# Weight loads split into groups with staged start-up, and gating, result and store moved one step later with reordered engine steps

A Trainium2 kernel in raw Bass, reviewed for correctness before it was run.

## The reference

~~~python
import numpy as np
import jax
import jax.numpy as jnp
def _softmax(x, axis=-1):
    return jax.nn.softmax(x, axis=axis)
def _gelu(x):
    return jax.nn.gelu(x, approximate=True)
def _silu(x):
    return jax.nn.silu(x)
def _sigmoid(x):
    return jax.nn.sigmoid(x)
def _layernorm(x, axis=-1, eps=1e-05):
    m = jnp.mean(x, axis=axis, keepdims=True)
    v = jnp.var(x, axis=axis, keepdims=True)
    return (x - m) / jnp.sqrt(v + eps)
def _scatter_add(tgt, idx, src, axis=0):
    return tgt.at[idx].add(src)
def _segment_sum(src, seg, n):
    return jax.ops.segment_sum(src, seg, n)
kernel_name = 'mk_audio_tower_d1_tok_aud1d1024_r4_9935ac'
def setup_inputs(seed: int=0):
    np.random.seed(seed)
    _w = jnp.asarray
    def _rec_inputs():
        import jax
        import jax.numpy as jnp
        _rk = jax.random.key(seed)
        x = -0.000392918 + 0.999932 * jax.random.normal(jax.random.fold_in(_rk, 1), (64, 4000), jnp.float32)
        return x
    x = _rec_inputs()
    def _L0_tok_setup():
        import jax, jax.numpy as jnp
        import numpy as np
        FRAME_SIZE = 256
        HOP_LENGTH = 64
        HIDDEN_DIM = 256
        BATCH = 32
        SIGNAL_LEN = 131072
        key = jax.random.key(seed)
        k1, k2 = jax.random.split(key)
        audio = jax.random.normal(k1, (BATCH, SIGNAL_LEN), dtype=jnp.float32)
        W = jax.random.normal(k2, (FRAME_SIZE, HIDDEN_DIM), dtype=jnp.float32) * 0.02
        b = jnp.zeros((HIDDEN_DIM,), dtype=jnp.float32)
        return {'audio': audio, 'W': W, 'b': b}
    _L0_tok_all = _L0_tok_setup()
    _L0_tok_in = {k: v for k, v in _L0_tok_all.items() if k in ('W', 'b')}
    del _L0_tok_all
    def _L0_attn_setup():
        import jax, jax.numpy as jnp
        import numpy as np
        from math import sqrt
        EMBED = 256
        HEADS = 16
        key = jax.random.key(seed)
        k1, k2, k3, k4, k5 = jax.random.split(key, 5)
        x = jax.random.normal(k1, (2, 512, EMBED), dtype=jnp.float32)
        s = 1.0 / sqrt(EMBED)
        W_qkv = jax.random.normal(k2, (EMBED, 3 * EMBED), dtype=jnp.float32) * s
        b_qkv = jax.random.normal(k3, (3 * EMBED,), dtype=jnp.float32) * 0.01
        W_out = jax.random.normal(k4, (EMBED, EMBED), dtype=jnp.float32) * s
        b_out = jax.random.normal(k5, (EMBED,), dtype=jnp.float32) * 0.01
        return {'x': x, 'W_qkv': W_qkv, 'b_qkv': b_qkv, 'W_out': W_out, 'b_out': b_out}
    _L0_attn_all = _L0_attn_setup()
    _L0_attn_in = {k: v for k, v in _L0_attn_all.items() if k in ('W_qkv', 'b_qkv', 'W_out', 'b_out')}
    del _L0_attn_all
    def _L0_ffn_setup():
        import jax, jax.numpy as jnp
        import numpy as np
        EXPERT_NUM = 8
        CAPACITY = 100
        key = jax.random.key(seed)
        k1, k2, k3 = jax.random.split(key, 3)
        B, S, H, E = (8, 512, 256, EXPERT_NUM)
        x = jax.random.normal(k1, (B, S, H), dtype=jnp.float32)
        w_gate = jax.random.normal(k2, (H, E), dtype=jnp.float32) * 0.02
        w_expert = jax.random.normal(k3, (H, H), dtype=jnp.float32) * 0.02
        b_expert = jnp.zeros((H,), dtype=jnp.float32)
        return {'x': x, 'w_gate': w_gate, 'w_expert': w_expert, 'b_expert': b_expert}
    _L0_ffn_all = _L0_ffn_setup()
    _L0_ffn_in = {k: v for k, v in _L0_ffn_all.items() if k in ('w_gate', 'w_expert', 'b_expert')}
    del _L0_ffn_all
    return {'x': x, 'L0_tok_W': _L0_tok_in['W'], 'L0_tok_b': _L0_tok_in['b'], 'L0_attn_W_qkv': _L0_attn_in['W_qkv'], 'L0_attn_b_qkv': _L0_attn_in['b_qkv'], 'L0_attn_W_out': _L0_attn_in['W_out'], 'L0_attn_b_out': _L0_attn_in['b_out'], 'L0_ffn_w_gate': _L0_ffn_in['w_gate'], 'L0_ffn_w_expert': _L0_ffn_in['w_expert'], 'L0_ffn_b_expert': _L0_ffn_in['b_expert']}
def reference(x, L0_tok_W, L0_tok_b, L0_attn_W_qkv, L0_attn_b_qkv, L0_attn_W_out, L0_attn_b_out, L0_ffn_w_gate, L0_ffn_w_expert, L0_ffn_b_expert):
    import jax
    import jax.numpy as jnp
    def _L0_tok_ref(audio, W, b):
        import jax, jax.numpy as jnp
        import numpy as np
        FRAME_SIZE = 256
        HOP_LENGTH = 64
        HIDDEN_DIM = 256
        BATCH = 32
        SIGNAL_LEN = 131072
        signal_length = audio.shape[1]
        num_frames = (signal_length - FRAME_SIZE) // HOP_LENGTH + 1
        indices = jnp.arange(FRAME_SIZE)[None, :] + jnp.arange(num_frames)[:, None] * HOP_LENGTH
        frames = audio[:, indices]
        window = jnp.hanning(FRAME_SIZE).astype(audio.dtype)
        frames = frames * window[None, None, :]
        out = jnp.einsum('bnf,fh->bnh', frames, W) + b
        return out
    def _L0_attn_ref(x, W_qkv, b_qkv, W_out, b_out):
        import jax, jax.numpy as jnp
        import numpy as np
        from math import sqrt
        EMBED = 256
        HEADS = 16
        B, N, E = x.shape
        H = HEADS
        d = E // H
        qkv = x @ W_qkv + b_qkv
        q, k, v = jnp.split(qkv, 3, axis=2)
        q = q.reshape(B, N, H, d)
        k = k.reshape(B, N, H, d)
        v = v.reshape(B, N, H, d)
        energy = jnp.einsum('bqhe,bkhe->bqhk', q, k)
        attn = jax.nn.softmax(energy, axis=-1) / sqrt(E)
        out = jnp.einsum('bihv,bvhd->bihd', attn, v)
        out = out.reshape(B, N, E)
        return out @ W_out + b_out
    def _L0_ffn_ref(x, w_gate, w_expert, b_expert):
        import jax, jax.numpy as jnp
        import numpy as np
        EXPERT_NUM = 8
        CAPACITY = 100
        B, S, H = x.shape
        E, C = (EXPERT_NUM, CAPACITY)
        hs = x.reshape(-1, H)
        logits = hs @ w_gate
        probs = jax.nn.softmax(logits, axis=1)
        best = jnp.argmax(probs, axis=1)
        mask = jax.nn.one_hot(best, E, dtype=jnp.int32)
        gate = jnp.sum(probs * mask.astype(probs.dtype), axis=1)
        locations = jnp.cumsum(mask, axis=0) - 1
        mask = mask * (locations < C).astype(jnp.int32)
        loc_sum = jnp.sum(locations * mask, axis=1)
        new_gates = gate[:, None] * mask.astype(probs.dtype)
        loc_oh = jax.nn.one_hot(loc_sum, C, dtype=probs.dtype)
        combine = new_gates[:, :, None] * loc_oh[:, None, :]
        dispatch = (combine != 0).astype(hs.dtype)
        dispatched = jnp.einsum('tec,th->ech', dispatch, hs).reshape(E * C, H)
        expert_out = dispatched @ w_expert + b_expert
        combined = combine.reshape(-1, E * C) @ expert_out
        return combined.reshape(B, S, H)
    h = _L0_tok_ref(x, L0_tok_W, L0_tok_b)
    h = h + _L0_attn_ref(_layernorm(h, axis=-1), L0_attn_W_qkv, L0_attn_b_qkv, L0_attn_W_out, L0_attn_b_out)
    h = h + _L0_ffn_ref(_layernorm(h, axis=-1), L0_ffn_w_gate, L0_ffn_w_expert, L0_ffn_b_expert)
    return h
_drawn_inputs = setup_inputs
def setup_inputs(seed=0):
    import zlib
    import numpy as np
    out = dict(_drawn_inputs(seed))
    spreads = {'L0_tok_b': (0.0, 0.1), 'L0_ffn_b_expert': (0.0, 0.1)}
    factors = {'L0_attn_b_qkv': 7.913}
    for name, (base, spread) in spreads.items():
        noise = np.random.default_rng([zlib.crc32(name.encode()), seed]).standard_normal(out[name].shape)
        drawn = base * np.exp(spread * noise) if base else spread * noise
        out[name] = jnp.asarray(drawn.astype(out[name].dtype))
    for name, factor in factors.items():
        out[name] = (out[name] * factor).astype(out[name].dtype)
    return out
~~~

## The kernel before

This version passed the check below.

~~~python
from contextlib import ExitStack
import concourse.bass as bass
from concourse import mybir
F32 = mybir.dt.float32
BF16 = mybir.dt.bfloat16
ALU = mybir.AluOpType
ACT = mybir.ActivationFunctionType
AX = mybir.AxisListType
BATCH, SAMPLES = 64, 4000
FRAME, HOP, HID = 256, 64, 256
HEADS, HD = 16, 16
EXPERTS, CAPACITY = 8, 100
TOK = (SAMPLES - FRAME) // HOP + 1
BLOCKS = TOK + 2
PAIRS = BATCH // 2
HALF = 64
P = 128
KC = HID // P
HG = HEADS // KC
HP = HEADS // 2
EPS = 1e-5
class Pair:
    def __init__(self, i, c):
        self.static = isinstance(i, int)
        self.i, self.c = i, c
        self.n = 2 * i + c
        self.par = c % 2
        self.half = i + c // 2
    def exists(self):
        return not self.static or 0 <= self.n < PAIRS
    def __add__(self, k):
        return Pair(self.i, self.c + k)
    def __sub__(self, k):
        return Pair(self.i, self.c - k)
LOOP_FROM, LOOP_TO = 4, PAIRS - 6
FIRST_STEP, LAST_STEP = -6, PAIRS + 1
def steps(eng, step):
    for t in range(FIRST_STEP, LOOP_FROM):
        step(Pair(0, t))
    with eng.Fori(0, (LOOP_TO - LOOP_FROM) // 2) as i:
        step(Pair(i, LOOP_FROM))
        step(Pair(i, LOOP_FROM + 1))
    for t in range(LOOP_TO, LAST_STEP + 1):
        step(Pair(0, t))
def after(eng, sem, pair, each=1):
    if pair.exists():
        eng.wait_ge(sem, (pair.n + 1) * each)
def after_latest(eng, *events):
    for sem, pair, each in events:
        if pair.exists():
            after(eng, sem, pair, each)
            return
def after_dma(eng, sems, pair, count):
    if pair.exists():
        eng.wait_ge(sems[pair.par], (pair.half + 1) * 16 * count)
def audio_tower(nc, x, tok_w, tok_b, w_qkv, b_qkv, w_out, b_out, w_gate, w_expert, b_expert,
                window, ident_in, order_in, out):
    with ExitStack() as ctx:
        def sb(name, shape, dt=F32):
            return ctx.enter_context(nc.sbuf_tensor(name, shape, dt))
        def ps(name, shape, dt=F32):
            return ctx.enter_context(nc.psum_tensor(name, shape, dt))
        def sem(name):
            return ctx.enter_context(nc.semaphore(name))
        ident = sb("ident", [P, P])
        order_f = sb("order_f", [P, 2 * P + EXPERTS])
        order = sb("order", [P, 2 * P], BF16)
        rank = order_f[:, 2 * P:2 * P + EXPERTS]
        win = sb("win", [P, KC])
        wtok = sb("wtok", [P, KC, HID])
        wqkv = sb("wqkv", [P, KC, 3 * HID])
        wout = sb("wout", [P, KC, HID])
        wffn = sb("wffn", [P, KC, HID + EXPERTS])
        tokb = sb("tokb", [P, HID])
        expb = sb("expb", [P, HID])
        outb = sb("outb", [P, HID])
        qkvb = sb("qkvb", [P, 3 * KC])
        qkb, vb = qkvb[:, 0:2 * KC], qkvb[:, 2 * KC:3 * KC]
        vb_wide = sb("vb_wide", [P, KC, P])
        sums_of = sb("sums_of", [P, 2 * HD])
        eps = sb("eps", [P, 1])
        half_exp = sb("half_exp", [P, 1])
        blk = [sb(f"blk{j}", [P, P]) for j in range(2)]
        blkT = [sb(f"blkT{j}", [P, P + 4]) for j in range(2)]
        h = [sb(f"h{j}", [P, HID]) for j in range(2)]
        xn = [sb(f"xn{j}", [P, HID]) for j in range(2)]
        xnT = [sb(f"xnT{j}", [P, KC, P]) for j in range(2)]
        qk = [sb(f"qk{j}", [P, 2 * KC, P]) for j in range(2)]
        kdiag = [sb(f"kdiag{j}", [P, KC * 2, HG, TOK]) for j in range(2)]
        vdiag = [sb(f"vdiag{j}", [P, 2, HP, 2 * HD]) for j in range(2)]
        top = [sb(f"top{j}", [P, HEADS]) for j in range(2)]
        shifted = [sb(f"shifted{j}", [P, HEADS, TOK]) for j in range(2)]
        prob = [sb(f"prob{j}", [P, HEADS, HALF]) for j in range(2)]
        probT = [sb(f"probT{j}", [P, HP, P]) for j in range(2)]
        rsum = [sb(f"rsum{j}", [P, KC, P]) for j in range(2)]
        attT = [sb(f"attT{j}", [P, KC, P]) for j in range(2)]
        h2 = [sb(f"h2_{j}", [P, HID]) for j in range(2)]
        xn2 = [sb(f"xn2_{j}", [P, HID]) for j in range(2)]
        xn2T = [sb(f"xn2T{j}", [P, KC, P]) for j in range(2)]
        y_raw = [sb(f"y_raw{j}", [P, HID + EXPERTS]) for j in range(2)]
        y = [sb(f"y{j}", [P, HID]) for j in range(2)]
        res = [sb(f"res{j}", [P, HID]) for j in range(2)]
        stat = [[sb(f"stat{l}_{j}", [P, 6]) for j in range(2)] for l in range(2)]
        mv = [[sb(f"mv{l}_{j}", [P, 2]) for j in range(2)] for l in range(2)]
        veps = [[sb(f"veps{l}_{j}", [P, 1]) for j in range(2)] for l in range(2)]
        rstd = [[sb(f"rstd{l}_{j}", [P, 1]) for j in range(2)] for l in range(2)]
        resid = sb("resid", [P, PAIRS * HID])
        gtop = [sb(f"gtop{j}", [P, 1]) for j in range(2)]
        glog = [sb(f"glog{j}", [P, EXPERTS]) for j in range(2)]
        gexp = [sb(f"gexp{j}", [P, EXPERTS]) for j in range(2)]
        gsum = [sb(f"gsum{j}", [P, 1]) for j in range(2)]
        gate = [sb(f"gate{j}", [P, 1]) for j in range(2)]
        ghit = [sb(f"ghit{j}", [P, EXPERTS]) for j in range(2)]
        gbest = [sb(f"gbest{j}", [P, 1]) for j in range(2)]
        mask = [sb(f"mask{j}", [P, EXPERTS], BF16) for j in range(2)]
        place = [sb(f"place{j}", [P, EXPERTS]) for j in range(2)]
        keep8 = [sb(f"keep8_{j}", [P, EXPERTS]) for j in range(2)]
        kept = [sb(f"kept{j}", [P, 1]) for j in range(2)]
        weight = [sb(f"weight{j}", [P, 1]) for j in range(2)]
        carry = sb("carry", [P, EXPERTS])
        ps_s = ps("ps_s", [P, KC, 512])
        ps_pT = ps("ps_pT", [P, HP, P])
        ps_qk = ps("ps_qk", [P, 2 * KC, P])
        ps_t = ps("ps_t", [P, 512])
        ps_p = ps("ps_p", [P, 512])
        ps_o = ps("ps_o", [P, 2, KC, P])
        s_weights = sem("s_weights")
        s_blocks = [sem(f"s_blocks{j}") for j in range(2)]
        s_kdiag = [sem(f"s_kdiag{j}") for j in range(2)]
        s_stored = [sem(f"s_stored{j}") for j in range(2)]
        s_zeroed = sem("s_zeroed")
        s_ready = sem("s_ready")
        s_vb_wide = sem("s_vb_wide")
        s_vb_mm = sem("s_vb_mm")
        s_outb = sem("s_outb")
        blkT_done = sem("blkT_done")
        tok_done = sem("tok_done")
        xnT_done = sem("xnT_done")
        qk_done = sem("qk_done")
        v_done = sem("v_done")
        score_done = sem("score_done")
        pT_done = sem("pT_done")
        pv_done = sem("pv_done")
        out_done = sem("out_done")
        xn2T_done = sem("xn2T_done")
        ffn_done = sem("ffn_done")
        count_done = sem("count_done")
        blkT_ready = sem("blkT_ready")
        xnT_ready = sem("xnT_ready")
        v_ready = sem("v_ready")
        prob_ready = sem("prob_ready")
        pT_ready = sem("pT_ready")
        xn2T_ready = sem("xn2T_ready")
        gsum_ready = sem("gsum_ready")
        qk_ready = sem("qk_ready")
        y_raw_ready = sem("y_raw_ready")
        h_ready = sem("h_ready")
        stat_ready = [sem(f"stat_ready{l}") for l in range(2)]
        mv_ready = [sem(f"mv_ready{l}") for l in range(2)]
        xn_ready = sem("xn_ready")
        top_ready = sem("top_ready")
        shifted_ready = sem("shifted_ready")
        rsum_ready = sem("rsum_ready")
        att_ready = sem("att_ready")
        h2_ready = sem("h2_ready")
        xn2_ready = sem("xn2_ready")
        gtop_ready = sem("gtop_ready")
        glog_ready = sem("glog_ready")
        ghit_ready = sem("ghit_ready")
        gbest_ready = sem("gbest_ready")
        mask_ready = sem("mask_ready")
        gate_ready = sem("gate_ready")
        place_ready = sem("place_ready")
        kept_ready = sem("kept_ready")
        weight_ready = sem("weight_ready")
        carry_ready = sem("carry_ready")
        res_ready = sem("res_ready")
        veps_ready = [sem(f"veps_ready{l}") for l in range(2)]
        rstd_ready = [sem(f"rstd_ready{l}") for l in range(2)]
        resid_ready = sem("resid_ready")
        y_ready = sem("y_ready")
        block = ctx.enter_context(nc.Block())
        def row(v):
            return bass.AP(tensor=v.tensor, offset=v.offset, ap=[[0, P], [1, v.shape[0]]])
        n_weights = 0
        @block.sync
        def _(sp):
            nonlocal n_weights
            loads = [
                (ident[:], ident_in),
                (win[:], window),
                (wtok[:], tok_w.rearrange("(c p) n -> p c n", p=P)),
                (tokb[:], row(tok_b)),
                (wqkv[:], w_qkv.rearrange("(c p) n -> p c n", p=P)),
                (qkvb[:], b_qkv),
                (wout[:], w_out.rearrange("(c p) n -> p c n", p=P)),
                (outb[:], row(b_out)),
                (wffn[:, :, 0:HID], w_expert.rearrange("(c p) n -> p c n", p=P)),
                (wffn[:, :, HID:], w_gate.rearrange("(c p) n -> p c n", p=P)),
                (expb[:], row(b_expert)),
                (order_f[:], order_in),
            ]
            def load_blocks(u):
                after(sp, blkT_done, u - 2)
                for b in range(2):
                    src = x[0:1, 0:P]
                    src = bass.AP(tensor=src.tensor, offset=(2 * u.n + b) * SAMPLES, ap=[[HOP, BLOCKS], [1, P]])
                    sp.dma_start(blk[u.par][HALF * b:HALF * b + BLOCKS, :], src).then_inc(s_blocks[u.par], 16)
            def spread_k(u):
                after(sp, qk_ready, u, 2 * KC)
                after(sp, score_done, u - 2, KC)
                for hh in range(HG):
                    rows = slice(HD * hh, HD * hh + HD)
                    src = qk[u.par][rows, KC:2 * KC, :].rearrange("p c (b n) -> p (c b) n", b=2)[:, :, 0:TOK]
                    sp.dma_start(kdiag[u.par][rows, :, hh, :], src).then_inc(s_kdiag[u.par], 16)
            def store(u):
                after(sp, res_ready, u)
                for b in range(2):
                    dst = bass.AP(tensor=out.tensor, offset=(2 * u.n + b) * TOK * HID, ap=[[HID, TOK], [1, HID]])
                    sp.dma_start(dst, res[u.par][HALF * b:HALF * b + TOK, :]).then_inc(s_stored[u.par], 16)
            sp.wait_ge(s_zeroed, 1)
            first = True
            def step(t):
                nonlocal first
                if (t - 2).exists():
                    store(t - 2)
                if (t + 2).exists():
                    if t.static and t.n == -2:
                        sp.wait_ge(s_zeroed, 2)
                    spread_k(t + 2)
                if (t + 6).exists():
                    load_blocks(t + 6)
                if first:
                    for dst, src in loads:
                        sp.dma_start(dst, src).then_inc(s_weights, 16)
                    first = False
            n_weights = 16 * len(loads)
            steps(sp, step)
            for j in range(2):
                sp.wait_ge(s_stored[j], PAIRS // 2 * 2 * 16)
        @block.gpsimd
        def _(pool):
            for t_ in blk:
                last = nc.gpsimd.memset(t_[:], 0.0)
            last.then_inc(s_zeroed, 1)
            for t_ in kdiag:
                last = nc.gpsimd.memset(t_[:], 0.0)
            last.then_inc(s_zeroed, 1)
            nc.gpsimd.memset(eps[:], EPS)
            nc.gpsimd.memset(half_exp[:], -0.5)
            for t_ in blkT + vdiag + prob + [carry, sums_of]:
                last = nc.gpsimd.memset(t_[:], 0.0)
            last.then_inc(s_zeroed, 1)
            pool.wait_ge(s_zeroed, 3)
            def inverse_deviation(l, u):
                after(pool, mv_ready[l], u)
                nc.gpsimd.tensor_tensor(veps[l][u.par][:], mv[l][u.par][:, 1:2], eps[:], ALU.add).then_inc(veps_ready[l], 1)
                after(pool, veps_ready[l], u)
                nc.gpsimd.tensor_tensor(rstd[l][u.par][:], veps[l][u.par][:], half_exp[:], ALU.pow).then_inc(rstd_ready[l], 1)
            def attention_residual(u):
                if u.static and u.n == 0:
                    pool.wait_ge(s_outb, 1)
                after(pool, h_ready, u)
                nc.gpsimd.tensor_tensor(resid[:, bass.ds(u.n * HID, HID)], h[u.par][:], outb[:], ALU.add).then_inc(resid_ready, 1)
            def expert_bias(u):
                after(pool, y_raw_ready, u)
                after(pool, res_ready, u - 2)
                nc.gpsimd.tensor_tensor(y[u.par][:], y_raw[u.par][:, 0:HID], expb[:], ALU.add).then_inc(y_ready, 1)
            def step(t):
                if (t - 2).exists():
                    expert_bias(t - 2)
                if (t - 1).exists():
                    inverse_deviation(1, t - 1)
                if (t + 3).exists():
                    inverse_deviation(0, t + 3)
                    attention_residual(t + 3)
            steps(pool, step)
        @block.scalar
        def _(act):
            act.wait_ge(s_zeroed, 3)
            def transposed_xn2(u):
                after(act, xn2T_done, u)
                after(act, ffn_done, u - 2)
                nc.scalar.copy(xn2T[u.par][:], ps_t[:, 0:HID]).then_inc(xn2T_ready, 1)
            def exponentials(u):
                after(act, shifted_ready, u, KC)
                after(act, pT_done, u - 2, KC)
                nc.scalar.activation(prob[u.par][:, :, 0:TOK], shifted[u.par][:], ACT.Exp).then_inc(prob_ready, 1)
            def values(u):
                after(act, v_done, u)
                after(act, pv_done, u - 2)
                for r in range(2):
                    rows = slice(HALF * r, HALF * r + HALF)
                    nc.scalar.copy(vdiag[u.par][rows, :, :, HD * r:HD * r + HD],
                                   ps_t[rows, 0:HID].rearrange("k (b p d) -> k b p d", b=2, d=HD)).then_inc(v_ready, 1)
            def queries_keys(u):
                after(act, qk_done, u)
                after(act, score_done, u - 2, KC)
                after_dma(act, s_kdiag, u - 2, HG)
                for m in range(2 * KC):
                    nc.scalar.activation(qk[u.par][:, m, :], ps_qk[:, m, :], ACT.Identity, bias=qkb[:, m:m + 1]).then_inc(qk_ready, 1)
            def expert(u):
                after(act, ffn_done, u)
                after(act, y_ready, u - 2)
                after(act, glog_ready, u - 2)
                nc.scalar.copy(y_raw[u.par][:], ps_p[:, 0:HID + EXPERTS]).then_inc(y_raw_ready, 1)
            def gate_sum(u):
                after(act, glog_ready, u)
                nc.scalar.activation(gexp[u.par][:], glog[u.par][:], ACT.Exp, accum_out=gsum[u.par][:]).then_inc(gsum_ready, 1)
            def transposed_blocks(u):
                after(act, blkT_done, u)
                after(act, tok_done, u - 2)
                nc.scalar.copy(blkT[u.par][:, 0:P], ps_t[:, 0:P]).then_inc(blkT_ready, 1)
            def transposed_probs(u):
                after(act, pv_done, u - 2)
                for g in range(KC):
                    if u.exists():
                        act.wait_ge(pT_done, u.n * KC + g + 1)
                    part = slice(g * HP // KC, (g + 1) * HP // KC)
                    nc.scalar.copy(probT[u.par][:, part, :], ps_pT[:, part, :]).then_inc(pT_ready, 1)
            def transposed_xn(u):
                after(act, xnT_done, u)
                after(act, v_done, u - 2)
                nc.scalar.copy(xnT[u.par][:], ps_t[:, 0:HID]).then_inc(xnT_ready, 1)
            def step(t):
                if (t - 2).exists():
                    expert(t - 2)
                if (t + 2).exists():
                    transposed_xn(t + 2)
                if t.exists():
                    exponentials(t)
                if (t + 2).exists():
                    queries_keys(t + 2)
                if (t + 1).exists():
                    values(t + 1)
                if (t - 2).exists():
                    gate_sum(t - 2)
                if t.exists():
                    transposed_probs(t)
                if (t + 4).exists():
                    transposed_blocks(t + 4)
                if (t - 1).exists():
                    transposed_xn2(t - 1)
            steps(act, step)
        @block.vector
        def _(dve):
            dve.wait_ge(s_weights, n_weights)
            dve.wait_ge(s_zeroed, 3)
            for c in range(KC):
                nc.vector.tensor_scalar(wtok[:, c, :], wtok[:, c, :], win[:, c:c + 1], None, ALU.mult)
                nc.vector.tensor_scalar(vb_wide[:, c, :], vb[:, c:c + 1].to_broadcast([P, P]), 1.0 / HID ** 0.5, None, ALU.mult).then_inc(s_vb_wide, 1)
            nc.vector.tensor_copy(order[:], order_f[:, 0:2 * P])
            for r in range(2):
                last = nc.vector.memset(sums_of[HALF * r:HALF * r + TOK, HD * r:HD * r + HD], HID ** 0.5)
            last.then_inc(s_ready, 1)
            dve.wait_ge(s_vb_mm, 1)
            nc.vector.tensor_tensor(outb[:], ps_p[:, 0:HID], outb[:], ALU.add).then_inc(s_outb, 1)
            def aggregate(l, u):
                nc.vector.bn_aggr(mv[l][u.par][:], stat[l][u.par][:]).then_inc(mv_ready[l], 1)
            def residual(u):
                after(dve, out_done, u)
                after(dve, resid_ready, u)
                nc.vector.tensor_tensor(h2[u.par][:], ps_p[:, 0:HID], resid[:, bass.ds(u.n * HID, HID)], ALU.add).then_inc(h2_ready, 1)
                after(dve, h2_ready, u)
                nc.vector.bn_stats(stat[1][u.par][:], h2[u.par][:]).then_inc(stat_ready[1], 1)
            def normalize2(u):
                after(dve, rstd_ready[1], u)
                after(dve, xn2T_done, u - 2)
                nc.vector.tensor_scalar(xn2[u.par][:], h2[u.par][:], mv[1][u.par][:, 0:1], rstd[1][u.par][:], ALU.subtract, ALU.mult).then_inc(xn2_ready, 1)
            def queue_places(u):
                j = u.par
                after(dve, gsum_ready, u)
                nc.vector.reciprocal(gate[j][:], gsum[j][:]).then_inc(gate_ready, 1)
                after(dve, count_done, u)
                after(dve, carry_ready, u - 1)
                nc.vector.tensor_tensor(place[j][:], ps_qk[:, 0, 0:EXPERTS], carry[:], ALU.add).then_inc(place_ready, 1)
                nc.vector.tensor_tensor(carry[:], ps_qk[:, 0, EXPERTS:2 * EXPERTS], carry[:], ALU.add).then_inc(carry_ready, 1)
                after(dve, place_ready, u)
                nc.vector.scalar_tensor_tensor(keep8[j][:], place[j][:], float(CAPACITY), mask[j][:], ALU.is_le, ALU.mult,
                                               accum_out=kept[j][:]).then_inc(kept_ready, 1)
                after(dve, kept_ready, u)
                after(dve, gate_ready, u)
                nc.vector.tensor_tensor(weight[j][:], kept[j][:], gate[j][:], ALU.mult).then_inc(weight_ready, 1)
            def result(u):
                after(dve, weight_ready, u)
                after(dve, y_ready, u)
                after_dma(dve, s_stored, u - 2, 2)
                nc.vector.scalar_tensor_tensor(res[u.par][:], y[u.par][:], weight[u.par][:], h2[u.par][:], ALU.mult, ALU.add).then_inc(res_ready, 1)
            def maximum(u, g):
                dve.wait_ge(score_done, u.n * KC + g + 1)
                nc.vector.tensor_reduce(top[u.par][:, g * HG:(g + 1) * HG],
                                        ps_s[:, g, 0:HG * TOK].rearrange("q (h k) -> q h k", h=HG), AX.X, ALU.max).then_inc(top_ready, 1)
            def shift(u, g):
                dve.wait_ge(top_ready, u.n * KC + g + 1)
                part = slice(g * HG, (g + 1) * HG)
                nc.vector.tensor_tensor(shifted[u.par][:, part, :], ps_s[:, g, 0:HG * TOK].rearrange("q (h k) -> q h k", h=HG),
                                        top[u.par][:, part].unsqueeze(2).to_broadcast([P, HG, TOK]), ALU.subtract).then_inc(shifted_ready, 1)
            def logits(u):
                j = u.par
                after(dve, y_raw_ready, u)
                nc.vector.tensor_reduce(gtop[j][:], y_raw[j][:, HID:], AX.X, ALU.max).then_inc(gtop_ready, 1)
                after(dve, gtop_ready, u)
                nc.vector.tensor_scalar(glog[j][:], y_raw[j][:, HID:], gtop[j][:], None, ALU.subtract).then_inc(glog_ready, 1)
            def best_expert(u):
                j = u.par
                after(dve, glog_ready, u)
                nc.vector.scalar_tensor_tensor(ghit[j][:], glog[j][:], 0.0, rank, ALU.is_ge, ALU.mult).then_inc(ghit_ready, 1)
                after(dve, ghit_ready, u)
                nc.vector.tensor_reduce(gbest[j][:], ghit[j][:], AX.X, ALU.max).then_inc(gbest_ready, 1)
                after(dve, gbest_ready, u)
                nc.vector.tensor_scalar(mask[j][:], rank, gbest[j][:], None, ALU.is_equal).then_inc(mask_ready, 1)
            def tokens(u):
                after(dve, tok_done, u)
                after(dve, resid_ready, u - 2)
                nc.vector.tensor_tensor(h[u.par][:], ps_p[:, 0:HID], tokb[:], ALU.add).then_inc(h_ready, 1)
                after(dve, h_ready, u)
                nc.vector.bn_stats(stat[0][u.par][:], h[u.par][:]).then_inc(stat_ready[0], 1)
            def normalize(u):
                after(dve, rstd_ready[0], u)
                after(dve, xnT_done, u - 2)
                nc.vector.tensor_scalar(xn[u.par][:], h[u.par][:], mv[0][u.par][:, 0:1], rstd[0][u.par][:], ALU.subtract, ALU.mult).then_inc(xn_ready, 1)
            def inverse_sums(u):
                after(dve, pv_done, u)
                nc.vector.reciprocal(rsum[u.par][:], ps_o[:, 1, :, :]).then_inc(rsum_ready, 1)
            def attention_out(u):
                after(dve, rsum_ready, u)
                after(dve, out_done, u - 2)
                nc.vector.tensor_tensor(attT[u.par][:], ps_o[:, 0, :, :], rsum[u.par][:], ALU.mult).then_inc(att_ready, 1)
            def step(t):
                if (t - 1).exists():
                    inverse_sums(t - 1)
                if (t + 2).exists():
                    normalize(t + 2)
                if (t - 1).exists():
                    attention_out(t - 1)
                if t.exists():
                    maximum(t, 0)
                    after(dve, prob_ready, t - 2)
                    shift(t, 0)
                    maximum(t, 1)
                    shift(t, 1)
                if (t - 2).exists():
                    logits(t - 2)
                if (t - 1).exists():
                    residual(t - 1)
                    after(dve, stat_ready[1], t - 1)
                if (t - 2).exists():
                    best_expert(t - 2)
                if (t - 1).exists():
                    aggregate(1, t - 1)
                if (t + 3).exists():
                    tokens(t + 3)
                if (t - 1).exists():
                    normalize2(t - 1)
                if (t + 3).exists():
                    after(dve, stat_ready[0], t + 3)
                if (t - 2).exists():
                    queue_places(t - 2)
                if (t + 3).exists():
                    aggregate(0, t + 3)
                if (t - 2).exists():
                    result(t - 2)
            steps(dve, step)
        @block.tensor
        def _(pe):
            pe.wait_ge(s_weights, n_weights)
            pe.wait_ge(s_vb_wide, KC)
            pe.wait_ge(s_ready, 1)
            for c in range(KC):
                last = nc.tensor.matmul(ps_p[:, 0:HID], vb_wide[:, c, :], wout[:, c, :], start=(c == 0), stop=(c == KC - 1))
            last.then_inc(s_vb_mm, 1)
            pe.wait_ge(s_outb, 1)
            def transpose_blocks(u):
                after_dma(pe, s_blocks, u, 2)
                after_latest(pe, (v_ready, u - 3, 2), (xnT_ready, u - 2, 1), (blkT_ready, u - 1, 1))
                nc.tensor.transpose(ps_t[:, 0:P], blk[u.par][:], ident[:]).then_inc(blkT_done, 1)
            def tokens(u):
                after(pe, blkT_ready, u)
                after_latest(pe, (h2_ready, u - 4, 1), (h_ready, u - 1, 1))
                for c in range(KC):
                    last = nc.tensor.matmul(ps_p[:, 0:HID], blkT[u.par][:, 2 * c:2 * c + P], wtok[:, c, :], start=(c == 0), stop=(c == KC - 1))
                last.then_inc(tok_done, 1)
            def transpose_xn(u):
                after(pe, xn_ready, u)
                after_latest(pe, (xn2T_ready, u - 4, 1), (blkT_ready, u + 1, 1))
                for c in range(KC):
                    last = nc.tensor.transpose(ps_t[:, P * c:P * c + P], xn[u.par][:, P * c:P * c + P], ident[:])
                last.then_inc(xnT_done, 1)
            def queries_keys(u):
                after(pe, xnT_ready, u)
                after_latest(pe, (carry_ready, u - 5, 1), (qk_ready, u - 1, 2 * KC))
                for m in range(2 * KC):
                    for c in range(KC):
                        last = nc.tensor.matmul(ps_qk[:, m, :], wqkv[:, c, P * m:P * m + P], xnT[u.par][:, c, :], start=(c == 0), stop=(c == KC - 1))
                last.then_inc(qk_done, 1)
            def values(u):
                after_latest(pe, (xnT_ready, u + 1, 1), (xn2T_ready, u - 3, 1))
                for b in range(2):
                    for c in range(KC):
                        for r in range(2):
                            w = wqkv[:, c, 2 * HID:3 * HID].rearrange("f (p r d) -> f r p d", r=2, d=HD)[:, r]
                            last = nc.tensor.matmul(ps_t[HALF * r:HALF * r + HALF, P * b:P * b + P],
                                                    xnT[u.par][:, c, HALF * b:HALF * b + HALF], w,
                                                    start=(c == 0), stop=(c == KC - 1))
                last.then_inc(v_done, 1)
            def scores(u):
                after_dma(pe, s_kdiag, u, HG)
                after(pe, qk_ready, u, 2 * KC)
                after(pe, shifted_ready, u - 1, KC)
                for g in range(KC):
                    for b in range(2):
                        last = nc.tensor.matmul(ps_s[HALF * b:HALF * b + HALF, g, 0:HG * TOK],
                                                qk[u.par][:, g, HALF * b:HALF * b + HALF],
                                                kdiag[u.par][:, 2 * g + b, :, :].rearrange("p h k -> p (h k)"), start=True, stop=True)
                    last.then_inc(score_done, 1)
            def transpose_probs(u):
                after(pe, prob_ready, u)
                after(pe, pT_ready, u - 1, KC)
                for p in range(HP):
                    last = nc.tensor.transpose(ps_pT[:, p, :], prob[u.par][:, 2 * p:2 * p + 2, :].rearrange("q h k -> q (h k)"), ident[:])
                    if p % (HP // KC) == HP // KC - 1:
                        last.then_inc(pT_done, 1)
            def weighted_values(u):
                after(pe, v_ready, u, 2)
                after(pe, att_ready, u - 1)
                quads = HP // KC
                for g in range(KC):
                    pe.wait_ge(pT_ready, u.n * KC + g + 1)
                    for b in range(2):
                        for c in range(quads):
                            p = g * quads + c
                            nc.tensor.matmul(ps_o[2 * HD * c:2 * HD * (c + 1), 0, g, HALF * b:HALF * b + HALF],
                                             vdiag[u.par][:, b, p, :], probT[u.par][:, p, HALF * b:HALF * b + HALF], start=True, stop=True)
                for c in range(quads):
                    last = nc.tensor.matmul(ps_o[2 * HD * c:2 * HD * (c + 1), 1, :, :], sums_of[:], probT[u.par][:, c::quads, :], start=True, stop=True)
                last.then_inc(pv_done, 1)
            def project(u):
                after(pe, att_ready, u)
                after_latest(pe, (y_raw_ready, u - 1, 1), (h_ready, u + 3, 1))
                for c in range(KC):
                    last = nc.tensor.matmul(ps_p[:, 0:HID], attT[u.par][:, c, :], wout[:, c, :], start=(c == 0), stop=(c == KC - 1))
                last.then_inc(out_done, 1)
            def transpose_xn2(u):
                after(pe, xn2_ready, u)
                after_latest(pe, (blkT_ready, u + 5, 1), (v_ready, u + 2, 2), (xn2T_ready, u - 1, 1))
                for c in range(KC):
                    last = nc.tensor.transpose(ps_t[:, P * c:P * c + P], xn2[u.par][:, P * c:P * c + P], ident[:])
                last.then_inc(xn2T_done, 1)
            def expert(u):
                after(pe, xn2T_ready, u)
                after_latest(pe, (h_ready, u + 4, 1), (h2_ready, u, 1))
                for c in range(KC):
                    last = nc.tensor.matmul(ps_p[:, 0:HID + EXPERTS], xn2T[u.par][:, c, :], wffn[:, c, :], start=(c == 0), stop=(c == KC - 1))
                last.then_inc(ffn_done, 1)
            def counts(u):
                after(pe, mask_ready, u)
                after_latest(pe, (qk_ready, u + 4, 2 * KC), (carry_ready, u - 1, 1))
                for c in range(2):
                    last = nc.tensor.matmul(ps_qk[:, 0, EXPERTS * c:EXPERTS * (c + 1)], order[:, P * c:P * c + P], mask[u.par][:], start=True, stop=True)
                last.then_inc(count_done, 1)
            def step(t):
                if t.exists():
                    scores(t)
                if (t - 2).exists():
                    expert(t - 2)
                if (t + 2).exists():
                    transpose_xn(t + 2)
                    queries_keys(t + 2)
                if (t - 1).exists():
                    project(t - 1)
                if (t + 1).exists():
                    values(t + 1)
                if t.exists():
                    transpose_probs(t)
                if (t + 3).exists():
                    tokens(t + 3)
                if (t - 2).exists():
                    counts(t - 2)
                if (t + 4).exists():
                    transpose_blocks(t + 4)
                if t.exists():
                    weighted_values(t)
                if (t - 1).exists():
                    transpose_xn2(t - 1)
            steps(pe, step)
_INS = ["x", "L0_tok_W", "L0_tok_b", "L0_attn_W_qkv", "L0_attn_b_qkv", "L0_attn_W_out", "L0_attn_b_out",
        "L0_ffn_w_gate", "L0_ffn_w_expert", "L0_ffn_b_expert"]
def kernel(**inputs):
    import numpy as np
    import concourse.bacc as bacc
    from concourse.bass_utils import run_bass_kernel_spmd
    window = np.hanning(FRAME).astype(np.float32).reshape(KC, P).T
    ident = np.eye(P, dtype=np.float32)
    real = (np.arange(P) % HALF < TOK)[:, None]
    upto = np.arange(P)[:, None] <= np.arange(P)[None, :]
    rank = np.broadcast_to(EXPERTS - np.arange(EXPERTS), (P, EXPERTS))
    order = np.concatenate([upto & real, np.broadcast_to(real, (P, P)), rank], 1).astype(np.float32)
    inputs = dict(inputs, L0_attn_b_qkv=np.asarray(inputs["L0_attn_b_qkv"]).reshape(3 * KC, P).T)
    nc = bacc.Bacc("TRN2", target_bir_lowering=False, num_devices=1)
    arrays, args = {}, []
    consts = {"window": window, "ident": ident, "order": order}
    for name in _INS + list(consts):
        a = np.ascontiguousarray(consts[name] if name in consts else inputs[name])
        arrays[f"in_{name}"] = a
        args.append(nc.dram_tensor(f"in_{name}", a.shape, mybir.dt.from_np(a.dtype), kind="ExternalInput").ap())
    out = nc.dram_tensor("out", (BATCH, TOK, HID), F32, kind="ExternalOutput").ap()
    audio_tower(nc, *args, out)
    r = run_bass_kernel_spmd(nc, [arrays], core_ids=[0])
    return r.results[0]["out"]
~~~

## The change

The change lets the pipeline start as soon as the tokeniser weights land. The single weight semaphore becomes four, and the value bias, output bias and order-matrix preparation move into the first steps. The queue placement, gate weighting, result and store of a pair run one step later, so the vector engine no longer waits for the counts matmul in the same step. The tensor and scalar engines take the transpose of the normalised tokens ahead of the expert matmul, and the loop bounds and last step are adjusted to fit.

~~~diff
--- before.py
+++ after.py
@@ -31,10 +31,10 @@
     def __add__(self, k):
         return Pair(self.i, self.c + k)
     def __sub__(self, k):
         return Pair(self.i, self.c - k)
-LOOP_FROM, LOOP_TO = 4, PAIRS - 6
-FIRST_STEP, LAST_STEP = -6, PAIRS + 1
+LOOP_FROM, LOOP_TO = 6, PAIRS - 6
+FIRST_STEP, LAST_STEP = -6, PAIRS + 2
 def steps(eng, step):
     for t in range(FIRST_STEP, LOOP_FROM):
         step(Pair(0, t))
     with eng.Fori(0, (LOOP_TO - LOOP_FROM) // 2) as i:
@@ -123,14 +123,18 @@
         ps_qk = ps("ps_qk", [P, 2 * KC, P])
         ps_t = ps("ps_t", [P, 512])
         ps_p = ps("ps_p", [P, 512])
         ps_o = ps("ps_o", [P, 2, KC, P])
-        s_weights = sem("s_weights")
+        s_w_tok = sem("s_w_tok")
+        s_w_qkv = sem("s_w_qkv")
+        s_w_out = sem("s_w_out")
+        s_w_ffn = sem("s_w_ffn")
         s_blocks = [sem(f"s_blocks{j}") for j in range(2)]
         s_kdiag = [sem(f"s_kdiag{j}") for j in range(2)]
         s_stored = [sem(f"s_stored{j}") for j in range(2)]
         s_zeroed = sem("s_zeroed")
-        s_ready = sem("s_ready")
+        s_wtok = sem("s_wtok")
+        s_order = sem("s_order")
         s_vb_wide = sem("s_vb_wide")
         s_vb_mm = sem("s_vb_mm")
         s_outb = sem("s_outb")
         blkT_done = sem("blkT_done")
@@ -181,25 +185,23 @@
         y_ready = sem("y_ready")
         block = ctx.enter_context(nc.Block())
         def row(v):
             return bass.AP(tensor=v.tensor, offset=v.offset, ap=[[0, P], [1, v.shape[0]]])
-        n_weights = 0
         @block.sync
         def _(sp):
-            nonlocal n_weights
             loads = [
-                (ident[:], ident_in),
-                (win[:], window),
-                (wtok[:], tok_w.rearrange("(c p) n -> p c n", p=P)),
-                (tokb[:], row(tok_b)),
-                (wqkv[:], w_qkv.rearrange("(c p) n -> p c n", p=P)),
-                (qkvb[:], b_qkv),
-                (wout[:], w_out.rearrange("(c p) n -> p c n", p=P)),
-                (outb[:], row(b_out)),
-                (wffn[:, :, 0:HID], w_expert.rearrange("(c p) n -> p c n", p=P)),
-                (wffn[:, :, HID:], w_gate.rearrange("(c p) n -> p c n", p=P)),
-                (expb[:], row(b_expert)),
-                (order_f[:], order_in),
+                (s_w_tok, wtok[:], tok_w.rearrange("(c p) n -> p c n", p=P)),
+                (s_w_tok, ident[:], ident_in),
+                (s_w_tok, win[:], window),
+                (s_w_tok, tokb[:], row(tok_b)),
+                (s_w_qkv, wqkv[:], w_qkv.rearrange("(c p) n -> p c n", p=P)),
+                (s_w_qkv, qkvb[:], b_qkv),
+                (s_w_out, wout[:], w_out.rearrange("(c p) n -> p c n", p=P)),
+                (s_w_out, outb[:], row(b_out)),
+                (s_w_ffn, wffn[:, :, 0:HID], w_expert.rearrange("(c p) n -> p c n", p=P)),
+                (s_w_ffn, wffn[:, :, HID:], w_gate.rearrange("(c p) n -> p c n", p=P)),
+                (s_w_ffn, expb[:], row(b_expert)),
+                (s_w_ffn, order_f[:], order_in),
             ]
             def load_blocks(u):
                 after(sp, blkT_done, u - 2)
                 for b in range(2):
@@ -221,21 +223,20 @@
             sp.wait_ge(s_zeroed, 1)
             first = True
             def step(t):
                 nonlocal first
-                if (t - 2).exists():
-                    store(t - 2)
+                if (t - 3).exists():
+                    store(t - 3)
                 if (t + 2).exists():
                     if t.static and t.n == -2:
                         sp.wait_ge(s_zeroed, 2)
                     spread_k(t + 2)
                 if (t + 6).exists():
                     load_blocks(t + 6)
                 if first:
-                    for dst, src in loads:
-                        sp.dma_start(dst, src).then_inc(s_weights, 16)
+                    for landed, dst, src in loads:
+                        sp.dma_start(dst, src).then_inc(landed, 16)
                     first = False
-            n_weights = 16 * len(loads)
             steps(sp, step)
             for j in range(2):
                 sp.wait_ge(s_stored[j], PAIRS // 2 * 2 * 16)
         @block.gpsimd
@@ -322,12 +323,12 @@
                 after(act, xnT_done, u)
                 after(act, v_done, u - 2)
                 nc.scalar.copy(xnT[u.par][:], ps_t[:, 0:HID]).then_inc(xnT_ready, 1)
             def step(t):
-                if (t - 2).exists():
-                    expert(t - 2)
                 if (t + 2).exists():
                     transposed_xn(t + 2)
+                if (t - 2).exists():
+                    expert(t - 2)
                 if t.exists():
                     exponentials(t)
                 if (t + 2).exists():
                     queries_keys(t + 2)
@@ -343,19 +344,27 @@
                     transposed_xn2(t - 1)
             steps(act, step)
         @block.vector
         def _(dve):
-            dve.wait_ge(s_weights, n_weights)
-            dve.wait_ge(s_zeroed, 3)
-            for c in range(KC):
-                nc.vector.tensor_scalar(wtok[:, c, :], wtok[:, c, :], win[:, c:c + 1], None, ALU.mult)
-                nc.vector.tensor_scalar(vb_wide[:, c, :], vb[:, c:c + 1].to_broadcast([P, P]), 1.0 / HID ** 0.5, None, ALU.mult).then_inc(s_vb_wide, 1)
-            nc.vector.tensor_copy(order[:], order_f[:, 0:2 * P])
-            for r in range(2):
-                last = nc.vector.memset(sums_of[HALF * r:HALF * r + TOK, HD * r:HD * r + HD], HID ** 0.5)
-            last.then_inc(s_ready, 1)
-            dve.wait_ge(s_vb_mm, 1)
-            nc.vector.tensor_tensor(outb[:], ps_p[:, 0:HID], outb[:], ALU.add).then_inc(s_outb, 1)
+            def window_weights():
+                dve.wait_ge(s_w_tok, 4 * 16)
+                for c in range(KC):
+                    nc.vector.tensor_scalar(wtok[:, c, :], wtok[:, c, :], win[:, c:c + 1], None, ALU.mult).then_inc(s_wtok, 1)
+            def value_bias():
+                dve.wait_ge(s_w_qkv, 2 * 16)
+                dve.wait_ge(s_zeroed, 3)
+                for c in range(KC):
+                    nc.vector.tensor_scalar(vb_wide[:, c, :], vb[:, c:c + 1].to_broadcast([P, P]), 1.0 / HID ** 0.5, None, ALU.mult).then_inc(s_vb_wide, 1)
+                for r in range(2):
+                    last = nc.vector.memset(sums_of[HALF * r:HALF * r + TOK, HD * r:HD * r + HD], HID ** 0.5)
+                last.then_inc(s_vb_wide, 1)
+            def output_bias():
+                dve.wait_ge(s_w_out, 2 * 16)
+                dve.wait_ge(s_vb_mm, 1)
+                nc.vector.tensor_tensor(outb[:], ps_p[:, 0:HID], outb[:], ALU.add).then_inc(s_outb, 1)
+            def token_order():
+                dve.wait_ge(s_w_ffn, 4 * 16)
+                nc.vector.tensor_copy(order[:], order_f[:, 0:2 * P]).then_inc(s_order, 1)
             def aggregate(l, u):
                 nc.vector.bn_aggr(mv[l][u.par][:], stat[l][u.par][:]).then_inc(mv_ready[l], 1)
             def residual(u):
                 after(dve, out_done, u)
@@ -366,16 +375,19 @@
             def normalize2(u):
                 after(dve, rstd_ready[1], u)
                 after(dve, xn2T_done, u - 2)
                 nc.vector.tensor_scalar(xn2[u.par][:], h2[u.par][:], mv[1][u.par][:, 0:1], rstd[1][u.par][:], ALU.subtract, ALU.mult).then_inc(xn2_ready, 1)
+            def gate_value(u):
+                after(dve, gsum_ready, u)
+                nc.vector.reciprocal(gate[u.par][:], gsum[u.par][:]).then_inc(gate_ready, 1)
             def queue_places(u):
                 j = u.par
-                after(dve, gsum_ready, u)
-                nc.vector.reciprocal(gate[j][:], gsum[j][:]).then_inc(gate_ready, 1)
                 after(dve, count_done, u)
                 after(dve, carry_ready, u - 1)
                 nc.vector.tensor_tensor(place[j][:], ps_qk[:, 0, 0:EXPERTS], carry[:], ALU.add).then_inc(place_ready, 1)
                 nc.vector.tensor_tensor(carry[:], ps_qk[:, 0, EXPERTS:2 * EXPERTS], carry[:], ALU.add).then_inc(carry_ready, 1)
+            def gate_weight(u):
+                j = u.par
                 after(dve, place_ready, u)
                 nc.vector.scalar_tensor_tensor(keep8[j][:], place[j][:], float(CAPACITY), mask[j][:], ALU.is_le, ALU.mult,
                                                accum_out=kept[j][:]).then_inc(kept_ready, 1)
                 after(dve, kept_ready, u)
@@ -426,22 +438,31 @@
                 after(dve, rsum_ready, u)
                 after(dve, out_done, u - 2)
                 nc.vector.tensor_tensor(attT[u.par][:], ps_o[:, 0, :, :], rsum[u.par][:], ALU.mult).then_inc(att_ready, 1)
             def step(t):
-                if (t - 1).exists():
-                    inverse_sums(t - 1)
+                if t.static and t.n == -2:
+                    value_bias()
+                if t.static and t.n == -1:
+                    output_bias()
+                    token_order()
                 if (t + 2).exists():
                     normalize(t + 2)
                 if (t - 1).exists():
+                    inverse_sums(t - 1)
                     attention_out(t - 1)
+                if (t - 3).exists():
+                    queue_places(t - 3)
                 if t.exists():
                     maximum(t, 0)
                     after(dve, prob_ready, t - 2)
                     shift(t, 0)
                     maximum(t, 1)
                     shift(t, 1)
                 if (t - 2).exists():
                     logits(t - 2)
+                if (t - 3).exists():
+                    gate_weight(t - 3)
+                    result(t - 3)
                 if (t - 1).exists():
                     residual(t - 1)
                     after(dve, stat_ready[1], t - 1)
                 if (t - 2).exists():
@@ -454,23 +475,26 @@
                     normalize2(t - 1)
                 if (t + 3).exists():
                     after(dve, stat_ready[0], t + 3)
                 if (t - 2).exists():
-                    queue_places(t - 2)
+                    gate_value(t - 2)
                 if (t + 3).exists():
                     aggregate(0, t + 3)
-                if (t - 2).exists():
-                    result(t - 2)
+            window_weights()
             steps(dve, step)
         @block.tensor
         def _(pe):
-            pe.wait_ge(s_weights, n_weights)
-            pe.wait_ge(s_vb_wide, KC)
-            pe.wait_ge(s_ready, 1)
-            for c in range(KC):
-                last = nc.tensor.matmul(ps_p[:, 0:HID], vb_wide[:, c, :], wout[:, c, :], start=(c == 0), stop=(c == KC - 1))
-            last.then_inc(s_vb_mm, 1)
-            pe.wait_ge(s_outb, 1)
+            pe.wait_ge(s_w_tok, 4 * 16)
+            pe.wait_ge(s_wtok, KC)
+            def output_bias():
+                pe.wait_ge(s_w_out, 2 * 16)
+                pe.wait_ge(s_vb_wide, KC + 1)
+                pe.wait_ge(h_ready, 2)
+                for c in range(KC):
+                    last = nc.tensor.matmul(ps_p[:, 0:HID], vb_wide[:, c, :], wout[:, c, :], start=(c == 0), stop=(c == KC - 1))
+                last.then_inc(s_vb_mm, 1)
+                pe.wait_ge(s_outb, 1)
+                pe.wait_ge(s_order, 1)
             def transpose_blocks(u):
                 after_dma(pe, s_blocks, u, 2)
                 after_latest(pe, (v_ready, u - 3, 2), (xnT_ready, u - 2, 1), (blkT_ready, u - 1, 1))
                 nc.tensor.transpose(ps_t[:, 0:P], blk[u.par][:], ident[:]).then_inc(blkT_done, 1)
@@ -481,9 +505,9 @@
                     last = nc.tensor.matmul(ps_p[:, 0:HID], blkT[u.par][:, 2 * c:2 * c + P], wtok[:, c, :], start=(c == 0), stop=(c == KC - 1))
                 last.then_inc(tok_done, 1)
             def transpose_xn(u):
                 after(pe, xn_ready, u)
-                after_latest(pe, (xn2T_ready, u - 4, 1), (blkT_ready, u + 1, 1))
+                after_latest(pe, (xn2T_ready, u - 3, 1), (blkT_ready, u + 1, 1))
                 for c in range(KC):
                     last = nc.tensor.transpose(ps_t[:, P * c:P * c + P], xn[u.par][:, P * c:P * c + P], ident[:])
                 last.then_inc(xnT_done, 1)
             def queries_keys(u):
@@ -558,14 +582,19 @@
                 for c in range(2):
                     last = nc.tensor.matmul(ps_qk[:, 0, EXPERTS * c:EXPERTS * (c + 1)], order[:, P * c:P * c + P], mask[u.par][:], start=True, stop=True)
                 last.then_inc(count_done, 1)
             def step(t):
+                if t.static and t.n == -2:
+                    pe.wait_ge(s_w_qkv, 2 * 16)
+                if t.static and t.n == -1:
+                    output_bias()
                 if t.exists():
                     scores(t)
+                if (t + 2).exists():
+                    transpose_xn(t + 2)
                 if (t - 2).exists():
                     expert(t - 2)
                 if (t + 2).exists():
-                    transpose_xn(t + 2)
                     queries_keys(t + 2)
                 if (t - 1).exists():
                     project(t - 1)
                 if (t + 1).exists():
~~~

## The check

The check is the build for the chip, then a run in the instruction-level simulator with its race detector on. The run must end, and the outputs must be finite and agree with the reference within bounds. The ways it can end:

A. it passes
B. a data race: two accesses to the same memory (SBUF, PSUM or DRAM) that nothing orders, a PSUM bank conflict among them
C. a semaphore race: a wait that different increments can meet, or an increment or clear that is not ordered with a wait and can change what the wait sees
D. deadlock or hang: instructions wait on each other for ever, whether the build finds the cycle, the simulator stops, or the run times out
E. NaN or inf turns up in an output or on the way
F. wrong values: finite, but they differ from the reference by more than the check allows
G. a read of memory that was never written or still holds another tile's data, or an access out of bounds
H. the build refuses the kernel: no space, an operand or instruction that the hardware rules do not allow, or a check of the builder such as low-precision accumulation
I. the chip stops the program with an error

## The review, before the run

**Least trusted place: the `ps_t` guard in `transpose_xn`.** `ps_t` is one PSUM bank. In step t the tensor engine uses it four times, in this order:
- `transpose_xn(t + 2)`
- `values(t + 1)`
- `transpose_blocks(t + 4)`
- `transpose_xn2(t - 1)`

Each use must wait for the scalar engine to drain the use before it. For `transpose_xn(u)` with u = t+2, the previous use is the last one of step t-1, `transpose_xn2(t-2)`, which is pair u-4. The old code waited on exactly that.

The new line is `after_latest(pe, (xn2T_ready, u - 3, 1), (blkT_ready, u + 1, 1))`. Pair u-3 is t-1, and its `transpose_xn2(t - 1)` is the last call of this same step. Moving `transpose_xn` ahead of `expert` does not alter its place relative to `transpose_xn2`, so the offset should not have moved.

With numbers:
- For t ≤ 0, u ≤ 2, pair u-3 does not exist, and the `blkT_ready` branch is taken safely.
- At t = 1, u = 3, pair 0 exists, and the tensor engine issues `wait_ge(xn2T_ready, 1)`.
- The only increment of `xn2T_ready` is in the scalar engine's `transposed_xn2(0)`. That first runs `after(act, xn2T_done, u)`, which needs `transpose_xn2(0)`.
- `transpose_xn2(0)` stands at the end of tensor step 1, behind the blocked wait.

The other engines then stop as well:
- Scalar stops earlier in step 1, at `transposed_xn(3)` on `xnT_done`.
- Vector stops in `residual(0)` on `out_done`, since `project(0)` comes later in tensor step 1.
- GpSimd stops in `inverse_deviation(1, 0)` on `mv_ready[1]`.
- Sync stops in `spread_k(3)` on `qk_ready`.

No other increment can release the wait.

**Start-up, steps -6 to 0.** A fault here would come first, and none is found.
- Weight groups: the tokeniser, qkv, out and ffn semaphores get 4, 2, 2 and 4 DMAs. The waits are 64, 32, 32 and 64, always the full total, so no partial count can pass.
- `wtok`: two increments of `s_wtok`, and the tensor engine waits for `KC` = 2.
- `s_vb_wide`: two plus one increments against a wait for `KC + 1`. `sums_of` is rewritten only after `s_zeroed` reaches 3.
- `ps_p` in `output_bias`: `pe.wait_ge(h_ready, 2)` covers the reads of tokens 0 and 1. `s_outb` then holds back tokens 2.
- GpSimd waits for `s_outb` in its step -3, but only after issuing `inverse_deviation(0, 0)`. Vector can therefore finish step -2 and reach `output_bias`, so there is no cycle.
- `wffn`, `expb` and `order` are covered through `s_order`; `qkvb` is covered through `qk_done`.

**Deferred gating, found safe.**
- `ps_qk`: `queries_keys(t+2)` waits for `carry_ready(t-3)`, now produced in vector step t after only `normalize(t+2)`, `inverse_sums(t-1)` and `attention_out(t-1)`. `counts(t-2)` waits for `qk_ready(t+2)`, or for `carry_ready(t-3)` near the end. Bank accesses stay ordered.
- `h2`: `result(t-3)` and `residual(t-1)` share a parity. The read precedes the write on the same engine, a pattern the passing kernel already uses for `carry`.
- `mask`: `best_expert(u)` follows `queue_places(u-2)` and `gate_weight(u-2)`, both in the step before.
- `gate`, `gsum`, `glog`: `gate_value(u-2)` waits for `gsum_ready` two steps before `logits(u)` overwrites `glog`.
- `y`, `res`: `expert_bias(u)` waits for `res_ready(u-2)`, and `result` waits for the store of u-2.

**Expert and scalar order.** Scalar now drains `transposed_xn` before `expert`, matching the tensor order. The `ps_p` chain expert, project, tokens keeps its correct offsets.

**Loop.** Steps 6 to 25 make ten trips, parity is preserved, t+6 reaches 31, and `LAST_STEP` 34 covers t-3 = 31. The numerics are unchanged.

Chances: A 2%, B 2%, C 1%, D 93%, E 0.3%, F 0.7%, G 0.5%, H 0.4%, I 0.1%.

Forecast: D.

## The result

The version deadlocked.

~~~text
DeadlockException: Deadlock detected!
simulate(): machine quiescent with 21 timeline(s) still parked — deadlock:
  core 0 I-114: parked on SemWait { wait: SyncWait { sync_type: semaphore, id: 135, ant_name: Some("qk_ready"), wait_mode: sem_ge_imm, wait_value: Some(16), wait_reg: None }, receive_overhead_ns: 0 }
  core 0 I-1199: parked on SemWait { wait: SyncWait { sync_type: semaphore, id: 124, ant_name: Some("out_done"), wait_mode: sem_ge_imm, wait_value: Some(1), wait_reg: None }, receive_overhead_ns: 11 }
  core 0 I-2165: parked on DeviceAcquire { device: Engine { engine: PE, component: WAIT_STAGE }, role: OTHER, parts: DeviceParts { mask: 65535, mode: 0 } }
  core 0 I-2165: parked on SemWait { wait: SyncWait { sync_type: semaphore, id: 133, ant_name: Some("xn2T_ready"), wait_mode: sem_ge_imm, wait_value: Some(1), wait_reg: None }, receive_overhead_ns: 29 }
  core 0 I-2166: parked on DeviceAcquire { device: Engine { engine: PE, component: WAIT_STAGE }, role: OTHER, parts: DeviceParts { mask: 65535, mode: 0 } }
  core 0 I-2168: parked on DeviceAcquire { device: Engine { engine: PE, component: WAIT_STAGE }, role: OTHER, parts: DeviceParts { mask: 65535, mode: 0 } }
  core 0 I-424: parked on SemWait { wait: SyncWait { sync_type: semaphore, id: 141, ant_name: Some("mv_ready1"), wait_mode: sem_ge_imm, wait_value: Some(1), wait_reg: None }, receive_overhead_ns: 35 }
  core 0 I-426: parked on DeviceAcquire { device: Engine { engine: Pool, component: WAIT_STAGE }, role: OTHER, parts: DeviceParts { mask: 65535, mode: 0 } }
  core 0 I-428: parked on DeviceAcquire { device: Engine { engine: Pool, component: WAIT_STAGE }, role: OTHER, parts: DeviceParts { mask: 65535, mode: 0 } }
  core 0 I-430: parked on DeviceAcquire { device: Engine { engine: Pool, component: WAIT_STAGE }, role: OTHER, parts: DeviceParts { mask: 65535, mode: 0 } }
  core 0 I-432: parked on DeviceAcquire { device: Engine { engine: Pool, component: WAIT_STAGE }, role: OTHER, parts: DeviceParts { mask: 65535, mode: 0 } }
  core 0 I-434: parked on DeviceAcquire { device: Engine { engine: Pool, component: WAIT_STAGE }, role: OTHER, parts: DeviceParts { mask: 65535, mode: 0 } }
  core 0 I-436: parked on DeviceAcquire { device: Engine { engine: Pool, component: WAIT_STAGE }, role: OTHER, parts: DeviceParts { mask: 65535, mode: 0 } }
  core 0 I-438: parked on DeviceAcquire { device: Engine { engine: Pool, component: WAIT_STAGE }, role: OTHER, parts: DeviceParts { mask: 65535, mode: 0 } }
[cut]
~~~

## The repair

A later version passed the same check. Against the failing version:

~~~diff
--- before.py
+++ after.py
@@ -367,6 +367,7 @@
             def aggregate(l, u):
                 nc.vector.bn_aggr(mv[l][u.par][:], stat[l][u.par][:]).then_inc(mv_ready[l], 1)
             def residual(u):
+                after(dve, res_ready, u - 2)
                 after(dve, out_done, u)
                 after(dve, resid_ready, u)
                 nc.vector.tensor_tensor(h2[u.par][:], ps_p[:, 0:HID], resid[:, bass.ds(u.n * HID, HID)], ALU.add).then_inc(h2_ready, 1)
@@ -506,7 +507,7 @@
                 last.then_inc(tok_done, 1)
             def transpose_xn(u):
                 after(pe, xn_ready, u)
-                after_latest(pe, (xn2T_ready, u - 3, 1), (blkT_ready, u + 1, 1))
+                after_latest(pe, (xn2T_ready, u - 4, 1), (blkT_ready, u + 1, 1))
                 for c in range(KC):
                     last = nc.tensor.transpose(ps_t[:, P * c:P * c + P], xn[u.par][:, P * c:P * c + P], ident[:])
                 last.then_inc(xnT_done, 1)
~~~

## Which parts matter

Each of these was run through the same check:

- only the part of the repair at lines 370 to 370 (from `after(dve, out_done, u)`) of the failing version: deadlocked, as before
- only the part of the repair at lines 509 to 509 (from `after_latest(pe, (xn2T_ready, u - 3, 1), (blkT_ready, u + 1, 1))`) of the failing version: failed with a data race ("RaceCondition: Single-core race (core 0) / WRITE(h2_0) without proper synchronization with prior op READ(h2_0) which is DVE instruction #75, but this WRITE is only synchronized with DVE instructions through #74. / Prior Instruction I-1289 : DVE TensorScalarPtr wait:S[y_ready]>=1 out=[dt.float32@res0_set:[[256, 128], [1, 256]]] in=[dt.float32@y0_set:[[256, 128], [1, 256]], dt.float32@weight0_set:[[1, 128], [1, 1]], dt.float32@h2_0_set:[[256, 128], [1, 256]]] op0=AluOpType.mult reverse0=False op1=AluOpType.add reverse1=False apply_transpose=False is_tensor")

## Why

The fault is the new guard in `transpose_xn`: `after_latest(pe, (xn2T_ready, u - 3, 1), (blkT_ready, u + 1, 1))`. The tensor engine's step t calls `transpose_xn(t + 2)` near its start and `transpose_xn2(t - 1)` as its last call. With u = t + 2, pair u - 3 is t - 1, so the guard asks for a transpose that the same engine issues later in the same step. The change moved `transpose_xn` ahead of `expert` but left it before `transpose_xn2`. The previous user of `ps_t` was still `transpose_xn2(t - 2)`, which is pair u - 4.

While u - 3 is negative, `after_latest` takes the `blkT_ready` branch. Step t = 1 has u = 3, and pair 0 exists, so the wait becomes `xn2T_ready` at least 1.

In tensor order the waiter, `transpose_xn(3)`, comes second in step 1, after `scores(1)`. `project(0)` follows it, and `transpose_xn2(0)` ends the step. The holder is the scalar engine's `transposed_xn2(0)`, last in its own step 1. It needs `xn2T_done`, which only that trailing transpose raises. The tensor engine therefore waits for its own later instruction.

The message agrees:
- I-2165 is parked on `xn2T_ready` with value 1. The tensor engine's other wait for that value, `expert(0)` in step 2, lies beyond `project(0)`.
- `out_done` at 1 is the vector engine's `residual(0)`, which shows that `project(0)` never completed.
- `mv_ready1` at 1 is GpSimd's `inverse_deviation(1, 0)`.
- `qk_ready` at 16 is sync's `spread_k(3)`, since (3 + 1) × 4 = 16.

The repair's `u - 4` removes the deadlock. It names the last use of `ps_t` in the step before, so the order on the bank is kept and the wait can be met. This is a cure.

The repair's other line, `after(dve, res_ready, u - 2)` in `residual`, has no part in the deadlock: alone it still deadlocked. It is still needed, because the offset alone failed with a race on `h2_0`. The prior read in that message waits for `y_ready` at 1 and writes `res0_set`, which is `result(0)`. The unordered write of the same buffer is `residual(2)`. Both stand in vector step 3 (t - 3 = 0, t - 1 = 2), which the deadlocked run never reached.

That race belongs to the same change. Before it, `result(t - 2)` ended step t, and `residual(t)` came in step t + 1. There `out_done` depends on `att_ready`, raised by an `attention_out` that follows that `result` on the vector engine. After the change `attention_out(t - 1)` precedes `result(t - 3)`, so the `out_done` chain no longer covers that read. The vector engine's own waits on `rsum_ready` in `attention_out`, on `top_ready` in `shift` and on `gtop_ready` in `logits`, whose increments also came after `result` before the change, now precede it as well. The added wait on `res_ready` orders the read before the write. The producer comes earlier in vector order, so the wait adds no cycle.

The evidence does not settle why the detector accepts the `carry` pair, a read followed by a write on the vector engine, and refuses the `h2` pair. The scalar engine's parked wait is not in the printed part of the message. By the code it is `transposed_xn(3)` on `xnT_done`.

## On a chip

The deadlock would hang a chip as well, because no engine can ever raise `xn2T_ready` past the waiting instruction; this rests on the code and on the Trainium skill's page "Debugging Trainium Hangs", which names unsatisfiable semaphore waits as a cause of kernel hangs. Whether the `h2` race behind it would harm data on a chip is not settled by anything shown.

## The review in hindsight

The review was right about the deadlock. The deciding step was to list the four uses of `ps_t` in a tensor step in code order and turn `u - 3` into t - 1, "the last call of this same step". Putting in t = 1 then gave the exact wait value, and the stopping points it named for vector, GpSimd and sync match the printed message.

It has one real flaw. It passed `h2` with "The read precedes the write on the same engine, a pattern the passing kernel already uses for `carry`." That assumed program order on one engine is enough for the detector, and the run with only the offset repaired reports a race on `h2_0`. Comparing vector orders would have shown the loss. In the old version an `attention_out`, whose `att_ready` feeds `out_done`, stood between the read in `result` and the write in `residual`. In the new one it stands before both, and `residual` waits on nothing that `result` raises.

## What to carry to other kernels

When calls are reordered or delayed in a software pipeline, list every user of each shared bank in the new code order, and derive each guard's pair offset from the user directly before it. Put in the first trip where the named pair exists, and check that its producer does not stand later on the waiting engine. Also look for orderings that held only through a chain of other semaphores: moving `result` past `attention_out`, `shift` and `logits` removed those for `h2`. A deadlock can hide a second fault in steps the run never reaches, so check the rest of the change as if it had run.
